# Reordering of the tensor, vector, scalar and GpSimd schedules in a two-layer convolutional attention kernel, with a dedicated operand for the clock-warming matmuls

A Trainium2 kernel in raw Bass, reviewed for correctness before it was run.

## The reference

~~~python
import numpy as np
import jax
import jax.numpy as jnp
def _softmax(x, axis=-1):
    return jax.nn.softmax(x, axis=axis)
def _gelu(x):
    return jax.nn.gelu(x, approximate=True)
def _silu(x):
    return jax.nn.silu(x)
def _sigmoid(x):
    return jax.nn.sigmoid(x)
def _layernorm(x, axis=-1, eps=1e-05):
    m = jnp.mean(x, axis=axis, keepdims=True)
    v = jnp.var(x, axis=axis, keepdims=True)
    return (x - m) / jnp.sqrt(v + eps)
def _scatter_add(tgt, idx, src, axis=0):
    return tgt.at[idx].add(src)
def _segment_sum(src, seg, n):
    return jax.ops.segment_sum(src, seg, n)
kernel_name = 'mk_conv_preact_d2_conv_nchw512_r4_0ec2b3'
def setup_inputs(seed: int=0):
    np.random.seed(seed)
    _w = jnp.asarray
    def _rec_inputs():
        import jax
        import jax.numpy as jnp
        _gk = jax.random.key(seed)
        x = -0.0003929 + 0.9999 * jax.random.normal(jax.random.fold_in(_gk, 1), (8, 128, 16, 16), jnp.float32)
        return x
    x = _rec_inputs()
    def _L0_conv_setup():
        import jax, jax.numpy as jnp
        import numpy as np
        KERNEL = 3
        DILATIONS = (1, 2, 4, 8)
        NUM_HEADS = 8
        def _unfold3x3(x, dil):
            B, d, H, W = x.shape
            p = dil * (KERNEL - 1) // 2
            xp = jnp.pad(x, ((0, 0), (0, 0), (p, p), (p, p)))
            patches = [xp[:, :, i * dil:i * dil + H, j * dil:j * dil + W] for i in range(KERNEL) for j in range(KERNEL)]
            return jnp.stack(patches, axis=2)
        def _dilate_attention(q, k, v, dil, heads):
            B, d, H, W = q.shape
            hd = d // heads
            scale = hd ** (-0.5)
            N = H * W
            kk = KERNEL * KERNEL
            qh = q.reshape(B, heads, hd, N)
            kp = _unfold3x3(k, dil).reshape(B, heads, hd, kk, N)
            vp = _unfold3x3(v, dil).reshape(B, heads, hd, kk, N)
            attn = jnp.einsum('bhdn,bhdkn->bhnk', qh, kp) * scale
            attn = jax.nn.softmax(attn, axis=-1)
            out = jnp.einsum('bhnk,bhdkn->bnhd', attn, vp)
            return out.reshape(B, H, W, d)
        key = jax.random.key(seed)
        k1, k2, k3 = jax.random.split(key, 3)
        dim = 128
        B, H, W = (8, 16, 16)
        x = jax.random.normal(k1, (B, dim, H, W), dtype=jnp.float32)
        w_qkv = jax.random.normal(k2, (3 * dim, dim), dtype=jnp.float32) * dim ** (-0.5)
        w_gate = jax.random.normal(k3, (len(DILATIONS), dim), dtype=jnp.float32) * dim ** (-0.5)
        b_gate = jnp.zeros((len(DILATIONS),), dtype=jnp.float32)
        return {'x': x, 'w_qkv': w_qkv, 'w_gate': w_gate, 'b_gate': b_gate}
    _L0_conv_all = _L0_conv_setup()
    _L0_conv_in = {k: v for k, v in _L0_conv_all.items() if k in ('w_qkv', 'w_gate', 'b_gate')}
    del _L0_conv_all
    def _L1_conv_setup():
        import jax, jax.numpy as jnp
        import numpy as np
        INC = 128
        OUC = 128
        DIM_1H = 32
        NUM_HS = INC // DIM_1H
        key = jax.random.key(seed)
        k1, k2, k3, k4, k5 = jax.random.split(key, 5)
        embedx = jax.random.normal(k1, (16, INC, 16, 16), dtype=jnp.float32)
        W_qkv = jax.random.normal(k2, (OUC, INC), dtype=jnp.float32) * INC ** (-0.5)
        b_qkv = jax.random.normal(k3, (OUC,), dtype=jnp.float32) * 0.02
        W_proj = jax.random.normal(k4, (OUC, INC), dtype=jnp.float32) * INC ** (-0.5)
        b_proj = jax.random.normal(k5, (OUC,), dtype=jnp.float32) * 0.02
        return {'embedx': embedx, 'W_qkv': W_qkv, 'b_qkv': b_qkv, 'W_proj': W_proj, 'b_proj': b_proj}
    _L1_conv_all = _L1_conv_setup()
    _L1_conv_in = {k: v for k, v in _L1_conv_all.items() if k in ('W_qkv', 'b_qkv', 'W_proj', 'b_proj')}
    del _L1_conv_all
    return {'x': x, 'L0_conv_w_qkv': _L0_conv_in['w_qkv'], 'L0_conv_w_gate': _L0_conv_in['w_gate'], 'L0_conv_b_gate': _L0_conv_in['b_gate'], 'L1_conv_W_qkv': _L1_conv_in['W_qkv'], 'L1_conv_b_qkv': _L1_conv_in['b_qkv'], 'L1_conv_W_proj': _L1_conv_in['W_proj'], 'L1_conv_b_proj': _L1_conv_in['b_proj']}
def reference(x, L0_conv_w_qkv, L0_conv_w_gate, L0_conv_b_gate, L1_conv_W_qkv, L1_conv_b_qkv, L1_conv_W_proj, L1_conv_b_proj):
    import jax
    import jax.numpy as jnp
    def _L0_conv_ref(x, w_qkv, w_gate, b_gate):
        import jax, jax.numpy as jnp
        import numpy as np
        KERNEL = 3
        DILATIONS = (1, 2, 4, 8)
        NUM_HEADS = 8
        def _unfold3x3(x, dil):
            B, d, H, W = x.shape
            p = dil * (KERNEL - 1) // 2
            xp = jnp.pad(x, ((0, 0), (0, 0), (p, p), (p, p)))
            patches = [xp[:, :, i * dil:i * dil + H, j * dil:j * dil + W] for i in range(KERNEL) for j in range(KERNEL)]
            return jnp.stack(patches, axis=2)
        def _dilate_attention(q, k, v, dil, heads):
            B, d, H, W = q.shape
            hd = d // heads
            scale = hd ** (-0.5)
            N = H * W
            kk = KERNEL * KERNEL
            qh = q.reshape(B, heads, hd, N)
            kp = _unfold3x3(k, dil).reshape(B, heads, hd, kk, N)
            vp = _unfold3x3(v, dil).reshape(B, heads, hd, kk, N)
            attn = jnp.einsum('bhdn,bhdkn->bhnk', qh, kp) * scale
            attn = jax.nn.softmax(attn, axis=-1)
            out = jnp.einsum('bhnk,bhdkn->bnhd', attn, vp)
            return out.reshape(B, H, W, d)
        B, C, H, W = x.shape
        nd = len(DILATIONS)
        bd = C // nd
        hpb = NUM_HEADS // nd
        qkv = jnp.einsum('bchw,oc->bohw', x, w_qkv)
        qkv = qkv.reshape(B, 3, nd, bd, H, W)
        outs = []
        for i, dil in enumerate(DILATIONS):
            q, k, v = (qkv[:, 0, i], qkv[:, 1, i], qkv[:, 2, i])
            o = _dilate_attention(q, k, v, dil, hpb)
            outs.append(jnp.transpose(o, (0, 3, 1, 2)))
        pooled = x.mean(axis=(2, 3))
        gate = jax.nn.softmax(pooled @ w_gate.T + b_gate, axis=-1)
        out = jnp.concatenate([outs[i] * gate[:, i][:, None, None, None] for i in range(nd)], axis=1)
        return out
    def _L1_conv_ref(embedx, W_qkv, b_qkv, W_proj, b_proj):
        import jax, jax.numpy as jnp
        import numpy as np
        INC = 128
        OUC = 128
        DIM_1H = 32
        NUM_HS = INC // DIM_1H
        b, c, h, w = embedx.shape
        hw = h * w
        p = jnp.einsum('oc,bchw->bohw', W_qkv, embedx) + b_qkv[None, :, None, None]
        ph = p.reshape(b, NUM_HS, DIM_1H, hw)
        q = ph
        k = ph
        v = ph
        scale = hw ** (-0.5)
        att = jnp.einsum('bhdn,bhen->bhde', q, k) * scale
        att = jax.nn.softmax(att, axis=-1)
        out = jnp.einsum('bhde,bhen->bhdn', att, v).reshape(b, c, h, w)
        out = jnp.einsum('oc,bchw->bohw', W_proj, out) + b_proj[None, :, None, None]
        return out
    def _gn(v, G=32, eps=1e-05):
        B_, C_, H_, W_ = v.shape
        g = v.reshape(B_, G, C_ // G, H_, W_)
        m = jnp.mean(g, axis=(2, 3, 4), keepdims=True)
        s = jnp.var(g, axis=(2, 3, 4), keepdims=True)
        return ((g - m) / jnp.sqrt(s + eps)).reshape(v.shape)
    def _ln_c(v, eps=1e-06):
        m = jnp.mean(v, axis=1, keepdims=True)
        s = jnp.var(v, axis=1, keepdims=True)
        return (v - m) / jnp.sqrt(s + eps)
    def _ln_t(v, eps=1e-05):
        m = jnp.mean(v, axis=-1, keepdims=True)
        s = jnp.var(v, axis=-1, keepdims=True)
        return (v - m) / jnp.sqrt(s + eps)
    def _to_tokens(v):
        B_, C_, H_, W_ = v.shape
        return v.reshape(B_, C_, H_ * W_).transpose(0, 2, 1)
    def _from_tokens(t, like):
        B_, C_, H_, W_ = like.shape
        return t.transpose(0, 2, 1).reshape(B_, C_, H_, W_)
    x = x + _L0_conv_ref(_gn(x), L0_conv_w_qkv, L0_conv_w_gate, L0_conv_b_gate)
    x = x + _L1_conv_ref(_gn(x), L1_conv_W_qkv, L1_conv_b_qkv, L1_conv_W_proj, L1_conv_b_proj)
    return x
_drawn_inputs = setup_inputs
def setup_inputs(seed=0):
    import zlib
    import numpy as np
    out = dict(_drawn_inputs(seed))
    spreads = {'L0_conv_b_gate': (0.0, 0.543)}
    factors = {'L0_conv_w_gate': 8.0, 'L1_conv_b_qkv': 4.119, 'L1_conv_b_proj': 3.984}
    for name, (base, spread) in spreads.items():
        noise = np.random.default_rng([zlib.crc32(name.encode()), seed]).standard_normal(out[name].shape)
        drawn = base * np.exp(spread * noise) if base else spread * noise
        out[name] = jnp.asarray(drawn.astype(out[name].dtype))
    for name, factor in factors.items():
        out[name] = (out[name] * factor).astype(out[name].dtype)
    return out
~~~

## The kernel before

This version passed the check below.

Parts that the change does not touch are left out, as marked.

~~~python
from contextlib import ExitStack
import concourse.bass as bass
from concourse import mybir
P = 128
B, H, W = 8, 16, 16
N = H * W
DIL = (1, 2, 4, 8)
ND = len(DIL)
CD = P // ND
HEADS = 2
HD = CD // HEADS
KK = 9
PHASES = 2
SLOTS = B // PHASES
QP = N // 4
QR = H // 4
GC = 4
H1 = 4
HD1 = P // H1
PAD = [d if d < 4 else 0 for d in DIL]
ROWS = [H + 2 * p for p in PAD]
EPS = 1e-5
SCALE0 = float(HD) ** -0.5
SCALE1 = float(N) ** -0.5
CENTRE_FIRST = (1, 0, 2)
GB = 2
GROUPS = B // GB
NORM_ON_ACT = (4, 1, 3, 5, 7)
X_PIECES = ((0,), (2,), (4,), (6,), (1, 3), (5, 7))
ARRIVAL = (0, 2, 6, 4, 1, 3, 5, 7)
NORMS_ON_DVE = ((2, 0), (3, 0), (3, 1))
NORMS_ON_ACT = ((0, 0), (0, 1), (1, 0), (1, 1), (2, 1))
PT_ON_DVE = ((2, 0), (2, 1))
PT_ON_ACT = ((0, 0), (0, 1), (1, 0), (1, 1), (3, 0), (3, 1))
MT_ON_DVE = ((0, 0), (3, 1))
MT_ON_ACT = ((0, 1), (1, 0), (1, 1), (2, 0), (2, 1), (3, 0))
POOL_SUMS = (ND, 2)
RSQRT_AFTER = ((1, 0, 4), (1, 1, 0))
F32 = mybir.dt.float32
ALU = mybir.AluOpType
ACT = mybir.ActivationFunctionType
AX = mybir.AxisListType
W_QKV, W_GATE, W_1T, W_PT, W_B1, W_BP, W_BG, W_END = 0, 384, 388, 516, 644, 645, 646, 650
C_ID, C_GRP, C_RED, C_DIL, C_END = 0, 128, 256, 384, 388
def columns(d, ci):
    co = (ci - 1) * d
    return max(0, -co), min(W, W - co), co
def pieces(s):
    d = DIL[s]
    if PAD[s]:
# ... lines 51 to 61 left out
ADDS = len(additions(0))
ADD_NEEDS = (1, 2, 2, 2, 3, 3, 3, 3)
# ... lines 64 to 71 left out
def build(nc, x, wpack, consts, selc, out):
    with ExitStack() as ctx:
        def sb(name, shape, dtype=F32):
            return ctx.enter_context(nc.sbuf_tensor(name, shape, dtype))
        def sem(name):
            return ctx.enter_context(nc.semaphore(name))
        xt = sb("xt", [P, B, N])
        xn = sb("xn", [P, B, N])
        wp = sb("wp", [P, W_END])
# ... lines 81 to 90 left out
        smax = sb("smax", [P, QP])
        ssum = sb("ssum", [P, QP])
        srec = sb("srec", [P, QP])
        sums = sb("sums", [P, B, 2])
        sums1 = sb("sums1", [P, B, 2])
        gst = sb("gst", [P, B, 2])
        gsq = sb("gsq", [P, B])
        gvar = sb("gvar", [P, B])
        mhalf = sb("mhalf", [P, B])
        rstd = sb("rstd", [P, B])
        nbias = sb("nbias", [P, B])
        warm = sb("warm", [P, 1])
        pooled = sb("pooled", [P, B])
        pexp = sb("pexp", [P, PHASES, P])
        glog = sb("glog", [P, PHASES, ND])
        gsh = sb("gsh", [P, PHASES, ND])
        gex = sb("gex", [P, PHASES, ND])
        gpick = sb("gpick", [P, PHASES, ND])
        gmax = sb("gmax", [P, PHASES])
        minus = sb("minus", [P, 1])
        per_n = sb("per_n", [P, 1])
        signs = sb("signs", [P, 2])
        gtwo = sb("gtwo", [P, PHASES, ND // 2])
        gsum = sb("gsum", [P, PHASES])
        grec = sb("grec", [P, PHASES])
# ... lines 116 to 124 left out
        arec = sb("arec", [P, GROUPS, GB])
        anorm = sb("anorm", [P, GROUPS, GB, HD1])
        mT = sb("mT", [P, GROUPS, GB, P])
        p1 = sb("p1", [P, GROUPS, GB, N])
        ps = ctx.enter_context(nc.psum_tensor("ps", [P, 8, 512], F32))
        SC = (4, 6)
        ST = 7
        PROJ_BANKS = (0, 1, 6)
        VALUE_BANKS = (4, 5)
        IDLE_BANK = 5
        BANK = (4, 6, 0, 2)
        HALF = 512 // 2
        Q_AT = {(0, 0): 512 * 5, (0, 1): 512 * 2, (0, 2): 512 * 3, (1, 0): 512 * 2, (1, 1): 512 * 3}
        DVE_PRODUCTS = list(Q_AT)
        POOL_PRODUCTS = [(0, 3), (1, 2), (1, 3)]
        SUM_ORDER = [(0, 0), (0, 1), (0, 3), (0, 2), (1, 0), (1, 2), (1, 1), (1, 3)]
        x_loaded = [sem(f"x_loaded{i}") for i in range(len(X_PIECES))]
        w_loaded = sem("w_loaded")
        rest_loaded = sem("rest_loaded")
        red_loaded = sem("red_loaded")
        id_loaded = sem("id_loaded")
        grp_loaded = sem("grp_loaded")
        sel_zeroed = sem("sel_zeroed")
        sel_loaded = sem("sel_loaded")
        halo_zeroed = sem("halo_zeroed")
        dve_settled = sem("dve_settled")
        cells_set = sem("cells_set")
        sum_ready = sem("sum_ready")
        square_ready = sem("square_ready")
        gstats_ready = sem("gstats_ready")
        nbias_ready = sem("nbias_ready")
        var_ready = sem("var_ready")
        rstd_ready = sem("rstd_ready")
        pool_settled = sem("pool_settled")
        xn_ready = sem("xn_ready")
        xn_act_ready = sem("xn_act_ready")
        pexp_ready = sem("pexp_ready")
        glog_ready = sem("glog_ready")
        gate_ready = sem("gate_ready")
        gshift_ready = sem("gshift_ready")
        gexp_ready = sem("gexp_ready")
        proj_ready = sem("proj_ready")
        proj_copied = sem("proj_copied")
        q_ready = sem("q_ready")
        qk_ready = sem("qk_ready")
        pool_qk_ready = sem("pool_qk_ready")
        scores_ready = sem("scores_ready")
# ... lines 172 to 191 left out
        mT_dve_copied = sem("mT_dve_copied")
        p1_ready = sem("p1_ready")
        p1_copied = sem("p1_copied")
        fin_ready = sem("fin_ready")
        out_ready = sem("out_ready")
        out_stored = sem("out_stored")
        ident = cs[:, C_ID:C_ID + P]
        def group(g):
            first = PHASES * GB * (g % 2) + g // 2
            return slice(first, first + PHASES * (GB - 1) + 1, PHASES)
        def batch(g, i):
            return group(g).start + PHASES * i
        tiles = [(1, 0, 0), (1, 3, 0), (0, 3, 0), (1, 1, 0), (1, 2, 0), (2, 0, 0), (2, 1, 0)]
        tiles += [(1, 0, 1), (1, 2, 1), (0, 2, 1), (1, 3, 1), (0, 3, 1), (1, 1, 1)]
        EARLY = len(tiles)
        tiles += [(2, 2, 0), (2, 3, 0)] + [(2, s, 1) for s in range(ND)]
        def copied_by(kind, s, ph):
            return tiles.index((kind, s, ph)) + 1
        def copy_source(n):
            if n < EARLY:
                return 512 * PROJ_BANKS[n % len(PROJ_BANKS)]
            pair, half = divmod(n - EARLY, 2)
            return 512 * VALUE_BANKS[pair % 2] + HALF * half
        def summed(ph, s):
            return SUM_ORDER.index((ph, s)) + 1
        def query_operands(ph, s, ci):
            c0, c1, co = columns(DIL[s], ci)
            in_psum = (ph, s) in Q_AT
            first = Q_AT[ph, s] if in_psum else (s * PHASES + ph) * N
            for n, ri, dri, r0, dr, a0, da, rows in pieces(s):
                o = view(qk[s], (3 * ci + ri) * N + r0 * W + c0, [[dri * N + dr * W, n], [W, rows], [1, c1 - c0]])
# ... lines 223 to 228 left out
        def piece_of(b):
            return [b in piece for piece in X_PIECES].index(True)
        LAST_UNIT = ND - 1
        def of_phase(ph):
# ... lines 233 to 244 left out
        def _(sp):
            xv = x.rearrange("b c n -> c b n")
            def load_x(i):
                bs = x_slice(i)
                sp.dma_start(xt[:, bs, :], xv[:, bs, :]).then_inc(x_loaded[i], 16)
            load_x(0)
            sp.dma_start(cs[:, C_GRP:C_GRP + P], consts[:, C_GRP:C_GRP + P]).then_inc(grp_loaded, 16)
# ... lines 252 to 268 left out
        def _(pool):
# ... lines 270 to 287 left out
            for ph in range(PHASES):
                bs = of_phase(ph)
                rsqrt(ph, bs)
                pool.wait_ge(rstd_ready, ph + 1)
                nc.gpsimd.tensor_tensor(nbias[:, bs], gst[:, bs, 0], rstd[:, bs], ALU.mult).then_inc(nbias_ready, 1)
            def multiply_qk(ph, s):
                pool.wait_ge(proj_copied, max(copied_by(0, s, ph), copied_by(1, s, ph)))
                if ph:
                    pool.wait_ge(scores_ready, summed(0, s))
                for ci in range(3):
                    for o, a, b in query_operands(ph, s, ci):
                        last = nc.gpsimd.tensor_tensor(o, a, b, ALU.mult)
                last.then_inc(pool_qk_ready, 1)
            multiply_qk(0, 3)
            pool.wait_ge(nbias_ready, PHASES)
            link(nc.gpsimd.tensor_tensor(pooled[:], sums[:, :, 0], view(per_n, 0, [[0, B]]), ALU.mult))
            link(nc.gpsimd.tensor_tensor(pooled[:], pooled[:], rstd[:], ALU.mult))
            link(nc.gpsimd.tensor_tensor(pooled[:], pooled[:], nbias[:], ALU.add))
            for ph in range(PHASES):
                dst = pexp[:, ph, :].rearrange("p (i j h) -> p i j h", j=SLOTS, h=HEADS)
                nc.gpsimd.tensor_copy(dst, view(pooled, ph, [[0, P // (SLOTS * HEADS)], [PHASES, SLOTS], [0, HEADS]])
                                      ).then_inc(pexp_ready, 1)
            multiply_qk(1, 2)
            pool.wait_ge(gexp_ready, 1)
            pool.wait_ge(red_loaded, 16)
            nc.gpsimd.tensor_tensor(gpick[:], gex[:], view(cs, C_DIL, [[0, PHASES], [1, ND]]), ALU.mult)
            link(nc.gpsimd.tensor_tensor(gtwo[:], gex[:, :, 0:2], gex[:, :, 2:4], ALU.add))
            link(nc.gpsimd.tensor_tensor(gsum[:], gtwo[:, :, 0], gtwo[:, :, 1], ALU.add))
            link(nc.gpsimd.tensor_tensor(grec[:], gsum[:], view(minus, 0, [[0, PHASES]]), ALU.pow))
            link(nc.gpsimd.tensor_tensor(gpick[:, :, 0:2], gpick[:, :, 0:2], gpick[:, :, 2:4], ALU.add))
            link(nc.gpsimd.tensor_tensor(gsel[:], gpick[:, :, 0], gpick[:, :, 1], ALU.add))
            nc.gpsimd.tensor_tensor(gate[:], gsel[:], grec[:], ALU.mult).then_inc(gate_ready, 1)
            multiply_qk(1, 3)
            base = 0
            for ph in range(PHASES):
                for s in range(POOL_SUMS[ph]):
                    for n, (target, slot, after) in enumerate(additions(s)):
# ... lines 325 to 330 left out
                        nc.gpsimd.tensor_tensor(o, a, b, ALU.add).then_inc(added, 1)
                        if (ph, s, n) in RSQRT_AFTER:
                            g = RSQRT_AFTER.index((ph, s, n))
                            rsqrt(PHASES + g, group(g))
                    base += ADDS
            for g in range(len(RSQRT_AFTER), GROUPS):
                rsqrt(PHASES + g, group(g))
        @block.scalar
        def _(act):
            xv = x.rearrange("b c n -> c b n")
            for i in (1, 3):
                bs = x_slice(i)
                act.dma_start(xt[:, bs, :], xv[:, bs, :]).then_inc(x_loaded[i], 16)
            act.wait_ge(cells_set, 1)
            nc.scalar.activation(warm[:], mhalf[:, 0:1], ACT.Exp)
            def square_sum(n):
                b = ARRIVAL[n]
                act.wait_ge(x_loaded[piece_of(b)], 16)
                nc.scalar.activation(xn1[:, b // GB, b % GB, :], xt[:, b, :], ACT.Square,
                                     accum_out=sums[:, b, 1:2]).then_inc(square_ready, 1)
            def first_norm(b):
                act.wait_ge(nbias_ready, b % PHASES + 1)
                nc.scalar.activation(xn[:, b, :], xt[:, b, :], ACT.Identity, bias=nbias[:, b:b + 1],
                                     scale=rstd[:, b:b + 1]).then_inc(xn_act_ready, 1)
            def copy_tile(n):
                kind, s, ph = tiles[n]
                if n == 0:
                    act.wait_ge(halo_zeroed, 1)
                act.wait_ge(proj_ready, n + 1 if n < EARLY else n + 2 - (n - EARLY) % 2)
                src = view(ps, copy_source(n), [[1, N]])
                if kind == 0:
                    nc.scalar.copy(q[:, s, ph, :], src).then_inc(proj_copied, 1)
                else:
                    dst = (k, v)[kind - 1][s][:, ph, PAD[s]:PAD[s] + H, :]
                    nc.scalar.copy(dst, src.rearrange("p (r c) -> p r c", c=W)).then_inc(proj_copied, 1)
            def gate_exp():
                act.wait_ge(gshift_ready, 1)
# ... lines 368 to 383 left out
            def copy_projection(g, i):
                act.wait_ge(p1_ready, GB * g + i + 1)
                nc.scalar.activation(p1[:, g, i, :], ps[:, BANK[g] + i, 0:N], ACT.Identity,
                                     bias=wp[:, W_B1:W_B1 + 1]).then_inc(p1_copied, 1)
            def copy_pT(g, i):
                act.wait_ge(pT_ready, GB * g + i + 1)
                nc.scalar.copy(pT[:, g, 2 * i:2 * i + 2, :].rearrange("p a n -> p (a n)"),
                               ps[:, BANK[g] + i, 0:N]).then_inc(pT_copied, 1)
            def attention_exp(g):
                act.wait_ge(ashift_ready, g + 1)
                nc.scalar.activation(aex[:, g], ash[:, g], ACT.Exp, scale=SCALE1).then_inc(aexp_ready, 1)
            def copy_fused(g, i):
                act.wait_ge(mT_ready, GB * g + i + 1)
                nc.scalar.copy(mT[:, g, i, :], ps[:, BANK[g] + i, 0:P]).then_inc(mT_copied, 1)
            for n in range(5):
                square_sum(n)
            first_norm(4)
            for n in range(5, 7):
                square_sum(n)
            copy_tile(0)
            square_sum(7)
            for n in range(1, 4):
                copy_tile(n)
            first_norm(1)
            first_norm(3)
            copy_tile(4)
            first_norm(5)
            first_norm(7)
            for n in range(5, 10):
                copy_tile(n)
            gate_exp()
            for n in range(10, 12):
                copy_tile(n)
            softmax_exp(0)
            for n in range(12, EARLY + 2):
                copy_tile(n)
            softmax_exp(1)
            for n in range(EARLY + 2, len(tiles)):
                copy_tile(n)
            squares(0)
            squares(1)
            for i in range(2):
                norm(0, i)
            for i in range(2):
                norm(1, i)
            for i in range(2):
                copy_projection(0, i)
# ... lines 431 to 449 left out
            copy_pT(3, 1)
            attention_exp(3)
            for i in range(2):
                copy_fused(2, i)
            copy_fused(3, 0)
        @block.vector
        def _(dve):
            settled = [0]
            def link(ins):
                settled[0] += 1
                ins.then_inc(dve_settled, 1)
                dve.wait_ge(dve_settled, settled[0])
            link(nc.vector.memset(signs[:, 0:1], -1.0))
            link(nc.vector.memset(signs[:, 1:2], 1.0))
            t = qk[0][:].rearrange("p (a i) (r c) -> p a (i r) c", i=3, c=W)
            nc.vector.memset(t[:, 0, :, 0:DIL[0]], 0.0)
            link(nc.vector.memset(t[:, 2, :, W - DIL[0]:W], 0.0))
            def norm_variance(n, bs, bank):
                dve.wait_ge(gstats_ready, n + 1)
                count = len(range(B)[bs])
                link(nc.vector.tensor_tensor(gst[:, bs, :], ps[:, bank, 0:2 * count].rearrange("p (b t) -> p b t", t=2),
                                             view(signs, 0, [[0, count], [1, 2]]), ALU.mult))
                link(nc.vector.tensor_tensor(gsq[:, bs], gst[:, bs, 0], gst[:, bs, 0], ALU.mult))
                nc.vector.scalar_tensor_tensor(out=gvar[:, bs], in0=gst[:, bs, 1], scalar=EPS, in1=gsq[:, bs],
                                               op0=ALU.add, op1=ALU.subtract).then_inc(var_ready, 1)
# ... lines 475 to 477 left out
            def first_variance(ph):
                norm_variance(ph, of_phase(ph), ST)
            def second_variance(g):
                norm_variance(PHASES + g, group(g), BANK[g])
            def second_norm_bias(g):
                norm_bias(PHASES + g, group(g))
            def channel_sum(n):
                b = ARRIVAL[n]
                dve.wait_ge(x_loaded[piece_of(b)], 16)
                nc.vector.tensor_reduce(sums[:, b, 0:1], xt[:, b, :], AX.X, ALU.add).then_inc(sum_ready, 1)
            def first_norm(b):
                dve.wait_ge(rstd_ready, b % PHASES + 1)
                nc.vector.tensor_scalar(xn[:, b, :], xt[:, b, :], gst[:, b, 0:1], rstd[:, b:b + 1],
                                        ALU.add, ALU.mult).then_inc(xn_ready, 1)
            def gate_shift():
                dve.wait_ge(glog_ready, 1)
                dve.wait_ge(rest_loaded, 16)
# ... lines 495 to 497 left out
                nc.vector.tensor_tensor(gsh[:], glog[:], view(gmax, 0, [[1, PHASES], [0, ND]]),
                                        ALU.subtract).then_inc(gshift_ready, 1)
            def multiply_qk(ph, s, ci):
                if ci == 0:
                    dve.wait_ge(proj_copied, copied_by(1, s, ph))
                    dve.wait_ge(q_ready, DVE_PRODUCTS.index((ph, s)) + 1)
                if ph and ci == 0:
                    dve.wait_ge(scores_ready, summed(0, s))
                for o, a, b in query_operands(ph, s, ci):
                    last = nc.vector.tensor_tensor(o, a, b, ALU.mult)
                if ci == 2:
                    last.then_inc(qk_ready, 1)
            def softmax_shift(ph):
                dve.wait_ge(scores_ready, ND * (ph + 1))
# ... lines 512 to 517 left out
            def softmax_divide(ph):
# ... lines 519 to 522 left out
                nc.vector.scalar_tensor_tensor(out=prob[:, ph, :, :], in0=view(ps, 512 * SC[ph], [[QP, KK], [1, QP]]),
                                               scalar=gate[:, ph:ph + 1], in1=view(srec, 0, [[0, KK], [1, QP]]),
                                               op0=ALU.mult, op1=ALU.mult).then_inc(prob_ready, 1)
            def multiply_pv(ph, s, chunk):
                ci = CENTRE_FIRST[chunk]
                c = 12 * ph + 3 * s + chunk
                if chunk == 0:
                    dve.wait_ge(proj_copied, copied_by(2, s, ph))
                dve.wait_ge(spread_ready, c + 1)
                if ph and chunk == 0:
# ... lines 533 to 552 left out
            def add_last_column():
                s, middle = LAST_UNIT, 7
                dve.wait_ge(pv_ready, 12 * PHASES)
                for n, ri in enumerate((0, 2)):
# ... lines 557 to 561 left out
                    nc.vector.tensor_tensor(o, o, a, ALU.add).then_inc(last_added, 1)
            def first_residual(g):
                for i in range(GB):
                    dve.wait_ge(restored, GB * g + i + 1)
                    b = batch(g, i)
                    nc.vector.scalar_tensor_tensor(out=x1[:, b, :], in0=ps[:, BANK[g] + i, 0:N], scalar=1.0,
                                                   in1=xt[:, b, :], op0=ALU.mult, op1=ALU.add,
                                                   accum_out=sums1[:, b, 0:1]).then_inc(sum_ready, 1)
            def attention_shift(g):
                dve.wait_ge(att_ready, g + 1)
                att = ps[:, BANK[g]:BANK[g] + GB, 0:HD1]
                link(nc.vector.tensor_reduce(amax[:, g], att, AX.X, ALU.max))
                nc.vector.tensor_tensor(ash[:, g], att, view(amax, GB * g, [[1, GB], [0, HD1]]),
# ... lines 575 to 581 left out
            def copy_pT(g, i):
                dve.wait_ge(pT_ready, GB * g + i + 1)
                nc.vector.tensor_copy(pT[:, g, 2 * i:2 * i + 2, :].rearrange("p a n -> p (a n)"),
                                      ps[:, BANK[g] + i, 0:N]).then_inc(pT_dve_copied, 1)
            def copy_fused(g, i):
                dve.wait_ge(mT_ready, GB * g + i + 1)
                nc.vector.tensor_copy(mT[:, g, i, :], ps[:, BANK[g] + i, 0:P]).then_inc(mT_dve_copied, 1)
            def second_residual(g, i):
                dve.wait_ge(fin_ready, GB * g + i + 1)
                b = batch(g, i)
                nc.vector.scalar_tensor_tensor(out=x1[:, b, :], in0=ps[:, BANK[g] + i, 0:N],
                                               scalar=wp[:, W_BP:W_BP + 1], in1=x1[:, b, :], op0=ALU.add,
                                               op1=ALU.add).then_inc(out_ready, 1)
# ... lines 595 to 600 left out
                channel_sum(n)
            first_variance(0)
            first_norm(0)
            first_norm(2)
            first_norm(6)
            for n in range(4, 8):
                channel_sum(n)
            multiply_qk(0, 0, 0)
            first_variance(1)
            for i in range(1, 3):
                multiply_qk(0, 0, i)
            for i in range(3):
                multiply_qk(0, 1, i)
            for i in range(3):
                multiply_qk(0, 2, i)
            for i in range(2):
                multiply_qk(1, 0, i)
            gate_shift()
            multiply_qk(1, 0, 2)
            softmax_shift(0)
            softmax_divide(0)
            for i in range(3):
                multiply_qk(1, 1, i)
            for i in range(3):
                multiply_pv(0, 0, i)
            for i in range(2):
                multiply_pv(0, 1, i)
            softmax_shift(1)
            multiply_pv(0, 1, 2)
            softmax_divide(1)
            for s in range(2, ND):
                for i in range(3):
                    multiply_pv(0, s, i)
            for s in range(2):
                for i in range(3):
                    multiply_pv(1, s, i)
            for i in range(2):
                multiply_pv(1, 2, i)
            first_residual(0)
            multiply_pv(1, 2, 2)
            first_residual(1)
            multiply_pv(1, 3, 0)
            second_variance(0)
            multiply_pv(1, 3, 1)
            second_variance(1)
            multiply_pv(1, 3, 2)
            add_neighbours(1, 2)
            second_norm_bias(0)
            second_norm_bias(1)
            add_last_column()
            attention_shift(0)
            attention_shift(1)
            attention_divide(0)
            first_residual(2)
            first_residual(3)
            copy_fused(0, 0)
            second_variance(2)
            attention_divide(1)
            second_variance(3)
            second_norm_bias(2)
            norm(2, 0)
            second_norm_bias(3)
# ... lines 663 to 673 left out
            second_residual(1, 1)
            for i in range(2):
                second_residual(2, i)
            copy_fused(3, 1)
            for i in range(2):
                second_residual(3, i)
        @block.tensor
        def _(pe):
            def mm(o, w, m, start=True, stop=True):
                return nc.tensor.matmul(o, w, m, start=start, stop=stop)
            def keep_clock(n, bank=IDLE_BANK):
                for _ in range(n):
                    mm(ps[:, bank, 0:P], xt[:, 0, 0:P], xt[:, 0, 0:P])
            def first_stats(ph):
                if ph == 0:
                    pe.wait_ge(grp_loaded, 16)
                else:
                    pe.wait_ge(var_ready, ph)
                pe.wait_ge(sum_ready, SLOTS * (ph + 1))
                pe.wait_ge(square_ready, SLOTS * (ph + 1))
                mm(ps[:, ST, 0:2 * SLOTS].rearrange("p (j t) -> p j t", t=2), cs[:, C_GRP:C_GRP + P],
                   sums[:, of_phase(ph), :]).then_inc(gstats_ready, 1)
            def project_to(at, kind, s, ph):
                w0 = W_QKV + P * kind + CD * s
                for j in range(SLOTS):
                    last = mm(view(ps, at, [[1, N]], 32 * j, 32), wp[:, w0:w0 + CD], xn[:, PHASES * j + ph, :])
                return last
            def wait_norms(ph):
                for j in range(SLOTS):
                    b = PHASES * j + ph
                    every = [PHASES * i + h for h in range(PHASES) for i in range(SLOTS)]
                    same = [x for x in every if (x in NORM_ON_ACT) == (b in NORM_ON_ACT)]
                    pe.wait_ge(xn_act_ready if b in NORM_ON_ACT else xn_ready, same.index(b) + 1)
            def project(n):
                if n >= EARLY:
                    pe.wait_ge(prob_ready, 1)
                    if n >= EARLY + 4:
                        pe.wait_ge(proj_copied, EARLY + 2)
                elif n >= len(PROJ_BANKS):
                    pe.wait_ge(proj_copied, n - len(PROJ_BANKS) + 1)
                project_to(copy_source(n), *tiles[n]).then_inc(proj_ready, 1)
            def project_query(ph, s):
                if ph:
                    pe.wait_ge(qk_ready, DVE_PRODUCTS.index((0, s + 1)) + 1)
                project_to(Q_AT[ph, s], 0, s, ph).then_inc(q_ready, 1)
            def gate_logits():
                pe.wait_ge(pexp_ready, PHASES)
                pe.wait_ge(var_ready, PHASES)
                for ph in range(PHASES):
                    last = mm(ps[:, ST, 32 + ND * ph:32 + ND * ph + ND], pexp[:, ph, :], wp[:, W_GATE:W_GATE + ND])
                last.then_inc(glog_ready, 1)
            def sum_scores(ph, s):
                if s == 0 and ph:
                    pe.wait_ge(proj_copied, EARLY)
                    pe.wait_ge(gshift_ready, 1)
                if s == 0 and ph == 0:
                    pe.wait_ge(red_loaded, 16)
                if (ph, s) in DVE_PRODUCTS:
                    pe.wait_ge(qk_ready, DVE_PRODUCTS.index((ph, s)) + 1)
                else:
                    pe.wait_ge(pool_qk_ready, POOL_PRODUCTS.index((ph, s)) + 1)
                final = summed(ph, s) == ND * (ph + 1)
                w = cs[:, C_RED + 32 * s:C_RED + 32 * s + 32]
                for ci, n in ((0, 2), (2, 1)) if s == 0 else ((0, 1), (1, 1), (2, 1)):
                    c0, c1, _ = columns(DIL[s], ci) if s else (0, W, 0)
                    for j in range(4):
# ... lines 740 to 745 left out
                        m = view(qk[s], (3 * ci + i0) * N + QP * j + c0, dims(3 * N, N))
                        last = mm(o, w, m, start=(s == 0), stop=(final and ci > 0))
                last.then_inc(scores_ready, 1)
            def spread(ph, s, chunk):
                ci = CENTRE_FIRST[chunk]
                c = 12 * ph + 3 * s + chunk
                if c % 12 == 0:
                    pe.wait_ge(prob_ready, ph + 1)
                if c == 0:
                    pe.wait_ge(sel_loaded, 64)
                    pe.wait_ge(proj_copied, EARLY)
                if c == 1:
                    pe.wait_ge(qk_ready, len(DVE_PRODUCTS))
                if c >= 2:
                    pe.wait_ge(pv_ready, c - 1)
# ... lines 761 to 768 left out
                last.then_inc(spread_ready, 1)
            def restore(g):
                if g == 0:
                    pe.wait_ge(added, ADDS * POOL_SUMS[0])
                    pe.wait_ge(prob_ready, PHASES)
                    pe.wait_ge(proj_copied, len(tiles))
                    pe.wait_ge(id_loaded, 16)
                for i in range(GB):
# ... lines 777 to 801 left out
            def group_stats(g):
                pe.wait_ge(sum_ready, B + GB * (g + 1))
                pe.wait_ge(square_ready, B + GB * (g + 1))
                mm(ps[:, BANK[g], 0:2 * GB].rearrange("p (i t) -> p i t", t=2), cs[:, C_GRP:C_GRP + P],
                   sums1[:, group(g), :]).then_inc(gstats_ready, 1)
            def project_second(g, i):
                if (g, i) in NORMS_ON_DVE:
                    pe.wait_ge(xn1_ready, NORMS_ON_DVE.index((g, i)) + 1)
                else:
                    pe.wait_ge(xn1_act_ready, NORMS_ON_ACT.index((g, i)) + 1)
                pe.wait_ge(rest_loaded, 16)
                mm(ps[:, BANK[g] + i, 0:N], wp[:, W_1T:W_1T + P], xn1[:, g, i, :]).then_inc(p1_ready, 1)
            def transpose(g, i):
                pe.wait_ge(p1_copied, GB * g + i + 1)
                for t in range(2):
                    last = nc.tensor.transpose(ps[:, BANK[g] + i, P * t:P * t + P],
                                               p1[:, g, i, P * t:P * t + P], ident)
                last.then_inc(pT_ready, 1)
            def attention(g):
                for i in range(GB):
                    if (g, i) in PT_ON_DVE:
                        pe.wait_ge(pT_dve_copied, PT_ON_DVE.index((g, i)) + 1)
                    else:
                        pe.wait_ge(pT_copied, PT_ON_ACT.index((g, i)) + 1)
                    for t in range(2):
                        for h in range(H1):
                            w = pT[:, g, 2 * i + t, HD1 * h:HD1 * h + HD1]
                            last = mm(ps[32 * h:32 * h + 32, BANK[g] + i, 0:HD1], w, w,
                                      start=(t == 0), stop=(t == 1))
                last.then_inc(att_ready, 1)
            def fuse(g, i):
                pe.wait_ge(anorm_ready, g + 1)
                for h in range(H1):
                    rows = slice(HD1 * h, HD1 * h + HD1)
                    last = mm(ps[rows, BANK[g] + i, 0:P], anorm[rows, g, i, :], wp[rows, W_PT:W_PT + P])
                last.then_inc(mT_ready, 1)
            def finish(g, i):
                if (g, i) in MT_ON_DVE:
                    pe.wait_ge(mT_dve_copied, MT_ON_DVE.index((g, i)) + 1)
                else:
                    pe.wait_ge(mT_copied, MT_ON_ACT.index((g, i)) + 1)
                mm(ps[:, BANK[g] + i, 0:N], mT[:, g, i, :], p1[:, g, i, :]).then_inc(fin_ready, 1)
            pe.wait_ge(x_loaded[0], 16)
            keep_clock(4)
            first_stats(0)
            keep_clock(5)
            pe.wait_ge(w_loaded, 16)
            wait_norms(0)
            project(0)
            project_query(0, 0)
            for n in range(1, 3):
                project(n)
            first_stats(1)
            project(3)
            project_query(0, 1)
            project(4)
            project_query(0, 2)
            sum_scores(0, 0)
            for n in range(5, 7):
                project(n)
            wait_norms(1)
            project(7)
            sum_scores(0, 1)
            project_query(1, 0)
            for n in range(8, 10):
                project(n)
            gate_logits()
            sum_scores(0, 3)
            sum_scores(0, 2)
            for n in range(10, 13):
                project(n)
            project_query(1, 1)
            sum_scores(1, 0)
            sum_scores(1, 2)
            spread(0, 0, 0)
            for n in range(EARLY, EARLY + 2):
                project(n)
            spread(0, 0, 1)
            spread(0, 0, 2)
            spread(0, 1, 0)
            sum_scores(1, 1)
            spread(0, 1, 1)
            sum_scores(1, 3)
            spread(0, 1, 2)
            for n in range(EARLY + 2, EARLY + 4):
                project(n)
            spread(0, 2, 0)
            for n in range(EARLY + 4, EARLY + 6):
                project(n)
            for i in range(1, 3):
                spread(0, 2, i)
            for i in range(3):
                spread(0, 3, i)
            for s in range(2):
                for i in range(3):
                    spread(1, s, i)
            for i in range(2):
                spread(1, 2, i)
            restore(0)
            spread(1, 2, 2)
            restore(1)
            for i in range(2):
                spread(1, 3, i)
            group_stats(0)
            spread(1, 3, 2)
            group_stats(1)
            keep_clock(3, BANK[1] + 1)
            for i in range(2):
                project_second(0, i)
            for i in range(2):
                project_second(1, i)
            for i in range(2):
                transpose(0, i)
            transpose(1, 0)
            attention(0)
            transpose(1, 1)
            attention(1)
            sum_second()
            for i in range(2):
                fuse(0, i)
            pe.wait_ge(ashift_ready, 2)
            keep_clock(2, BANK[1] + 1)
            group_stats(2)
            finish(0, 0)
            keep_clock(2, BANK[1] + 1)
            group_stats(3)
            finish(0, 1)
            keep_clock(1, BANK[1] + 1)
            for i in range(2):
                fuse(1, i)
# ... lines 932 to 951 left out
def kernel(**inputs):
# ... lines 953 to 977 left out
    args = [nc.dram_tensor(n, a.shape, mybir.dt.from_np(a.dtype), kind="ExternalInput").ap() for n, a in arrays.items()]
    out = nc.dram_tensor("out_dram", (B, P, N), F32, kind="ExternalOutput").ap()
# ... lines 980 to 983 left out
~~~

## The change

The change reorders query projections, score sums and projection tiles so that dilation unit 2 is handled before unit 1. Gate logits move earlier, and tile `(2, 1, 0)` becomes the last early projection, filling a gap between two score sums. In the second half, residuals, statistics and the second layer's projections are interleaved earlier with the last spread and product chunks. The clock-warming matmuls read a memset tile `idle`, so they no longer wait for the first input piece, and a few more of them keep the tensor engine warm.

~~~diff
--- before.py
+++ after.py
@@ -34,9 +34,9 @@
 PT_ON_ACT = ((0, 0), (0, 1), (1, 0), (1, 1), (3, 0), (3, 1))
 MT_ON_DVE = ((0, 0), (3, 1))
 MT_ON_ACT = ((0, 1), (1, 0), (1, 1), (2, 0), (2, 1), (3, 0))
 POOL_SUMS = (ND, 2)
-RSQRT_AFTER = ((1, 0, 4), (1, 1, 0))
+RSQRT_AFTER = ((1, 0, 7), (1, 1, 2))
 F32 = mybir.dt.float32
 ALU = mybir.AluOpType
 ACT = mybir.ActivationFunctionType
 AX = mybir.AxisListType
@@ -99,8 +99,9 @@
         mhalf = sb("mhalf", [P, B])
         rstd = sb("rstd", [P, B])
         nbias = sb("nbias", [P, B])
         warm = sb("warm", [P, 1])
+        idle = sb("idle", [P, P])
         pooled = sb("pooled", [P, B])
         pexp = sb("pexp", [P, PHASES, P])
         glog = sb("glog", [P, PHASES, ND])
         gsh = sb("gsh", [P, PHASES, ND])
@@ -133,12 +134,12 @@
         VALUE_BANKS = (4, 5)
         IDLE_BANK = 5
         BANK = (4, 6, 0, 2)
         HALF = 512 // 2
-        Q_AT = {(0, 0): 512 * 5, (0, 1): 512 * 2, (0, 2): 512 * 3, (1, 0): 512 * 2, (1, 1): 512 * 3}
+        Q_AT = {(0, 0): 512 * 5, (0, 2): 512 * 3, (0, 1): 512 * 2, (1, 0): 512 * 3, (1, 1): 512 * 2}
         DVE_PRODUCTS = list(Q_AT)
         POOL_PRODUCTS = [(0, 3), (1, 2), (1, 3)]
-        SUM_ORDER = [(0, 0), (0, 1), (0, 3), (0, 2), (1, 0), (1, 2), (1, 1), (1, 3)]
+        SUM_ORDER = [(0, 0), (0, 2), (0, 1), (0, 3), (1, 0), (1, 2), (1, 1), (1, 3)]
         x_loaded = [sem(f"x_loaded{i}") for i in range(len(X_PIECES))]
         w_loaded = sem("w_loaded")
         rest_loaded = sem("rest_loaded")
         red_loaded = sem("red_loaded")
@@ -148,8 +149,9 @@
         sel_loaded = sem("sel_loaded")
         halo_zeroed = sem("halo_zeroed")
         dve_settled = sem("dve_settled")
         cells_set = sem("cells_set")
+        idle_set = sem("idle_set")
         sum_ready = sem("sum_ready")
         square_ready = sem("square_ready")
         gstats_ready = sem("gstats_ready")
         nbias_ready = sem("nbias_ready")
@@ -200,10 +202,10 @@
             first = PHASES * GB * (g % 2) + g // 2
             return slice(first, first + PHASES * (GB - 1) + 1, PHASES)
         def batch(g, i):
             return group(g).start + PHASES * i
-        tiles = [(1, 0, 0), (1, 3, 0), (0, 3, 0), (1, 1, 0), (1, 2, 0), (2, 0, 0), (2, 1, 0)]
-        tiles += [(1, 0, 1), (1, 2, 1), (0, 2, 1), (1, 3, 1), (0, 3, 1), (1, 1, 1)]
+        tiles = [(1, 0, 0), (1, 3, 0), (0, 3, 0), (1, 2, 0), (1, 1, 0), (2, 0, 0), (1, 2, 1), (0, 2, 1), (1, 0, 1)]
+        tiles += [(1, 3, 1), (0, 3, 1), (1, 1, 1), (2, 1, 0)]
         EARLY = len(tiles)
         tiles += [(2, 2, 0), (2, 3, 0)] + [(2, s, 1) for s in range(ND)]
         def copied_by(kind, s, ph):
             return tiles.index((kind, s, ph)) + 1
@@ -297,17 +299,17 @@
                 for ci in range(3):
                     for o, a, b in query_operands(ph, s, ci):
                         last = nc.gpsimd.tensor_tensor(o, a, b, ALU.mult)
                 last.then_inc(pool_qk_ready, 1)
-            multiply_qk(0, 3)
             pool.wait_ge(nbias_ready, PHASES)
             link(nc.gpsimd.tensor_tensor(pooled[:], sums[:, :, 0], view(per_n, 0, [[0, B]]), ALU.mult))
             link(nc.gpsimd.tensor_tensor(pooled[:], pooled[:], rstd[:], ALU.mult))
             link(nc.gpsimd.tensor_tensor(pooled[:], pooled[:], nbias[:], ALU.add))
             for ph in range(PHASES):
                 dst = pexp[:, ph, :].rearrange("p (i j h) -> p i j h", j=SLOTS, h=HEADS)
                 nc.gpsimd.tensor_copy(dst, view(pooled, ph, [[0, P // (SLOTS * HEADS)], [PHASES, SLOTS], [0, HEADS]])
                                       ).then_inc(pexp_ready, 1)
+            multiply_qk(0, 3)
             multiply_qk(1, 2)
             pool.wait_ge(gexp_ready, 1)
             pool.wait_ge(red_loaded, 16)
             nc.gpsimd.tensor_tensor(gpick[:], gex[:], view(cs, C_DIL, [[0, PHASES], [1, ND]]), ALU.mult)
@@ -408,15 +410,15 @@
             first_norm(3)
             copy_tile(4)
             first_norm(5)
             first_norm(7)
-            for n in range(5, 10):
+            for n in range(5, 9):
                 copy_tile(n)
             gate_exp()
-            for n in range(10, 12):
+            for n in range(9, 11):
                 copy_tile(n)
             softmax_exp(0)
-            for n in range(12, EARLY + 2):
+            for n in range(11, EARLY + 2):
                 copy_tile(n)
             softmax_exp(1)
             for n in range(EARLY + 2, len(tiles)):
                 copy_tile(n)
@@ -458,8 +460,9 @@
             def link(ins):
                 settled[0] += 1
                 ins.then_inc(dve_settled, 1)
                 dve.wait_ge(dve_settled, settled[0])
+            nc.vector.memset(idle[:], 1.0).then_inc(idle_set, 1)
             link(nc.vector.memset(signs[:, 0:1], -1.0))
             link(nc.vector.memset(signs[:, 1:2], 1.0))
             t = qk[0][:].rearrange("p (a i) (r c) -> p a (i r) c", i=3, c=W)
             nc.vector.memset(t[:, 0, :, 0:DIL[0]], 0.0)
@@ -609,18 +612,18 @@
             first_variance(1)
             for i in range(1, 3):
                 multiply_qk(0, 0, i)
             for i in range(3):
+                multiply_qk(0, 2, i)
+            for i in range(3):
                 multiply_qk(0, 1, i)
+            gate_shift()
             for i in range(3):
-                multiply_qk(0, 2, i)
-            for i in range(2):
                 multiply_qk(1, 0, i)
-            gate_shift()
-            multiply_qk(1, 0, 2)
             softmax_shift(0)
+            multiply_qk(1, 1, 0)
             softmax_divide(0)
-            for i in range(3):
+            for i in range(1, 3):
                 multiply_qk(1, 1, i)
             for i in range(3):
                 multiply_pv(0, 0, i)
             for i in range(2):
@@ -633,21 +636,21 @@
                     multiply_pv(0, s, i)
             for s in range(2):
                 for i in range(3):
                     multiply_pv(1, s, i)
-            for i in range(2):
-                multiply_pv(1, 2, i)
+            multiply_pv(1, 2, 0)
             first_residual(0)
+            multiply_pv(1, 2, 1)
+            first_residual(1)
             multiply_pv(1, 2, 2)
-            first_residual(1)
+            second_variance(0)
             multiply_pv(1, 3, 0)
-            second_variance(0)
-            multiply_pv(1, 3, 1)
             second_variance(1)
-            multiply_pv(1, 3, 2)
             add_neighbours(1, 2)
             second_norm_bias(0)
             second_norm_bias(1)
+            for i in range(1, 3):
+                multiply_pv(1, 3, i)
             add_last_column()
             attention_shift(0)
             attention_shift(1)
             attention_divide(0)
@@ -682,9 +685,9 @@
             def mm(o, w, m, start=True, stop=True):
                 return nc.tensor.matmul(o, w, m, start=start, stop=stop)
             def keep_clock(n, bank=IDLE_BANK):
                 for _ in range(n):
-                    mm(ps[:, bank, 0:P], xt[:, 0, 0:P], xt[:, 0, 0:P])
+                    mm(ps[:, bank, 0:P], idle[:], idle[:])
             def first_stats(ph):
                 if ph == 0:
                     pe.wait_ge(grp_loaded, 16)
                 else:
@@ -713,9 +716,9 @@
                     pe.wait_ge(proj_copied, n - len(PROJ_BANKS) + 1)
                 project_to(copy_source(n), *tiles[n]).then_inc(proj_ready, 1)
             def project_query(ph, s):
                 if ph:
-                    pe.wait_ge(qk_ready, DVE_PRODUCTS.index((0, s + 1)) + 1)
+                    pe.wait_ge(qk_ready, DVE_PRODUCTS.index((0, 2 - s)) + 1)
                 project_to(Q_AT[ph, s], 0, s, ph).then_inc(q_ready, 1)
             def gate_logits():
                 pe.wait_ge(pexp_ready, PHASES)
                 pe.wait_ge(var_ready, PHASES)
@@ -840,39 +843,38 @@
                     pe.wait_ge(mT_dve_copied, MT_ON_DVE.index((g, i)) + 1)
                 else:
                     pe.wait_ge(mT_copied, MT_ON_ACT.index((g, i)) + 1)
                 mm(ps[:, BANK[g] + i, 0:N], mT[:, g, i, :], p1[:, g, i, :]).then_inc(fin_ready, 1)
-            pe.wait_ge(x_loaded[0], 16)
-            keep_clock(4)
+            pe.wait_ge(idle_set, 1)
+            keep_clock(7)
             first_stats(0)
-            keep_clock(5)
+            keep_clock(6)
             pe.wait_ge(w_loaded, 16)
             wait_norms(0)
             project(0)
             project_query(0, 0)
             for n in range(1, 3):
                 project(n)
             first_stats(1)
             project(3)
+            project_query(0, 2)
+            project(4)
             project_query(0, 1)
-            project(4)
-            project_query(0, 2)
             sum_scores(0, 0)
-            for n in range(5, 7):
+            project(5)
+            gate_logits()
+            sum_scores(0, 2)
+            wait_norms(1)
+            for n in range(6, 9):
                 project(n)
-            wait_norms(1)
-            project(7)
+            project_query(1, 0)
             sum_scores(0, 1)
-            project_query(1, 0)
-            for n in range(8, 10):
-                project(n)
-            gate_logits()
             sum_scores(0, 3)
-            sum_scores(0, 2)
-            for n in range(10, 13):
+            for n in range(9, 12):
                 project(n)
             project_query(1, 1)
             sum_scores(1, 0)
+            project(12)
             sum_scores(1, 2)
             spread(0, 0, 0)
             for n in range(EARLY, EARLY + 2):
                 project(n)
@@ -887,30 +889,33 @@
                 project(n)
             spread(0, 2, 0)
             for n in range(EARLY + 4, EARLY + 6):
                 project(n)
-            for i in range(1, 3):
-                spread(0, 2, i)
+            spread(0, 2, 1)
+            pe.wait_ge(proj_copied, EARLY + 4)
+            keep_clock(2)
+            spread(0, 2, 2)
             for i in range(3):
                 spread(0, 3, i)
+            keep_clock(2)
             for s in range(2):
                 for i in range(3):
                     spread(1, s, i)
-            for i in range(2):
-                spread(1, 2, i)
+            spread(1, 2, 0)
             restore(0)
+            spread(1, 2, 1)
+            restore(1)
             spread(1, 2, 2)
-            restore(1)
-            for i in range(2):
-                spread(1, 3, i)
             group_stats(0)
+            spread(1, 3, 0)
+            group_stats(1)
+            keep_clock(2, BANK[1] + 1)
+            spread(1, 3, 1)
+            for i in range(2):
+                project_second(0, i)
+            for i in range(2):
+                project_second(1, i)
             spread(1, 3, 2)
-            group_stats(1)
-            keep_clock(3, BANK[1] + 1)
-            for i in range(2):
-                project_second(0, i)
-            for i in range(2):
-                project_second(1, i)
             for i in range(2):
                 transpose(0, i)
             transpose(1, 0)
             attention(0)
~~~

## The check

The check is the build for the chip, then a run in the instruction-level simulator with its race detector on. The run must end, and the outputs must be finite and agree with the reference within bounds. The ways it can end:

A. it passes
B. a data race: two accesses to the same memory (SBUF, PSUM or DRAM) that nothing orders, a PSUM bank conflict among them
C. a semaphore race: a wait that different increments can meet, or an increment or clear that is not ordered with a wait and can change what the wait sees
D. deadlock or hang: instructions wait on each other for ever, whether the build finds the cycle, the simulator stops, or the run times out
E. NaN or inf turns up in an output or on the way
F. wrong values: finite, but they differ from the reference by more than the check allows
G. a read of memory that was never written or still holds another tile's data, or an access out of bounds
H. the build refuses the kernel: no space, an operand or instruction that the hardware rules do not allow, or a check of the builder such as low-precision accumulation
I. the chip stops the program with an error

## The review, before the run

The riskiest part is the new tensor-engine order, because its queue is in order and the waits inside the helper functions were written for the old order.

**Early projections and phase-1 scores (least trusted).**
- The new `tiles` has 9 + 4 entries before `EARLY = len(tiles)`, so `EARLY` is 13, as before. Early tiles are 0 to 12, and tile 12 is now `(2, 1, 0)`.
- The tensor queue now runs `for n in range(9, 12): project(n)`, `project_query(1, 1)`, `sum_scores(1, 0)`, `project(12)`.
- `sum_scores` is unchanged. For `s == 0 and ph` it executes `pe.wait_ge(proj_copied, EARLY)`, a wait for 13.
- In the code shown, `proj_copied` rises only in `copy_tile`, once per tile and in tile order. The 13th increment is the copy of tile 12.
- `copy_tile(12)` waits `proj_ready >= 13`, and the 13th `proj_ready` increment comes from `project(12)`.
- `project(12)` sits behind `sum_scores(1, 0)` in the same queue. At that wait `proj_ready` is at most 12, so `proj_copied` is at most 12.
- The cycle is: tensor waits for scalar's copy of tile 12, and scalar waits for tensor's projection of tile 12. Nothing else breaks it.
- The old order ran `range(10, 13)` before `sum_scores(1, 0)`, so 13 was reachable.
- The data hazard needs only 12. Phase-1 scores start in bank 6, and tile 11 is the last tile there (11 % 3 = 2). Tile 12 uses bank 0. The threshold was not lowered when the tile moved.

**Does anything fail before that point?**
- `idle`: the memset increments `idle_set`, and the tensor engine waits for it before `keep_clock(7)`. Safe.
- Query banks: `(1, 0)` reuses bank 3 after `(0, 2)`, and `(1, 1)` reuses bank 2 after `(0, 1)`. The wait `DVE_PRODUCTS.index((0, 2 - s)) + 1` gives 2 and 3. Safe.
- `q_ready` order on the tensor engine is (0,0), (0,2), (0,1), (1,0), (1,1), matching `DVE_PRODUCTS` and the vector order.
- `SUM_ORDER` matches the order of the `sum_scores` calls, and `(0, 3)` is last in phase 0.
- Bank 5 holds query `(0, 0)` and then the last three score blocks. `sum_scores(0, 0)` waits `qk_ready >= 1`, so the query has been consumed.
- `wait_norms(1)` precedes `project(6)`, the first phase-1 tile.
- `gate_logits` needs `pexp_ready` 2. The pool now makes `pexp` before `multiply_qk(0, 3)`, so there is no cycle there.
- Scalar reaches copies 5 to 8, `gate_exp`, 9 and 10, `softmax_exp(0)`, then 11. `gate_shift` and `softmax_shift(0)` precede `multiply_qk(1, 1, 0)` on the vector engine, so copy 11 is reachable. It then stops at copy 12.

**Later parts, on their own.**
- The extra bank-5 `keep_clock(2)` waits `proj_copied >= EARLY + 4`, which covers both value tiles in bank 5.
- Bank 7 after `group_stats(1)` is free, because `sum_ready` covers both residuals.
- `spread` c needs c - 1 products. The order 18 to 23 around `restore`, `group_stats` and `project_second` closes against the vector order. `add_neighbours(1, 2)` should need 21 products, and 22 have been issued by then; its body is not shown.
- `RSQRT_AFTER` names adds that exist (8 per unit, pool units 0 and 1 in phase 1), and their variances do not depend on later pool work.
- `idle` costs 512 bytes per partition and one semaphore, so space is an unlikely problem.
- No dtype or layout changes, and no new uninitialised read.

The run should stop with the tensor engine at `proj_copied >= 13`, scalar at `proj_ready >= 13`, and vector and pool stalled behind them.

A 3%, B 2%, C 1%, D 91%, E 0.5%, F 1%, G 0.5%, H 0.5%, I 0.5%

Forecast: D

## The result

The version deadlocked.

~~~text
DeadlockException: Deadlock detected!
simulate(): machine quiescent with 33 timeline(s) still parked — deadlock:
  core 0 I-154: parked on SemWait { wait: SyncWait { sync_type: semaphore, id: 141, ant_name: Some("pv_ready"), wait_mode: sem_ge_imm, wait_value: Some(1), wait_reg: None }, receive_overhead_ns: 35 }
  core 0 I-156: parked on DeviceAcquire { device: Engine { engine: Pool, component: WAIT_STAGE }, role: OTHER, parts: DeviceParts { mask: 65535, mode: 0 } }
  core 0 I-158: parked on DeviceAcquire { device: Engine { engine: Pool, component: WAIT_STAGE }, role: OTHER, parts: DeviceParts { mask: 65535, mode: 0 } }
  core 0 I-160: parked on DeviceAcquire { device: Engine { engine: Pool, component: WAIT_STAGE }, role: OTHER, parts: DeviceParts { mask: 65535, mode: 0 } }
  core 0 I-162: parked on DeviceAcquire { device: Engine { engine: Pool, component: WAIT_STAGE }, role: OTHER, parts: DeviceParts { mask: 65535, mode: 0 } }
  core 0 I-164: parked on DeviceAcquire { device: Engine { engine: Pool, component: WAIT_STAGE }, role: OTHER, parts: DeviceParts { mask: 65535, mode: 0 } }
  core 0 I-166: parked on DeviceAcquire { device: Engine { engine: Pool, component: WAIT_STAGE }, role: OTHER, parts: DeviceParts { mask: 65535, mode: 0 } }
  core 0 I-168: parked on DeviceAcquire { device: Engine { engine: Pool, component: WAIT_STAGE }, role: OTHER, parts: DeviceParts { mask: 65535, mode: 0 } }
  core 0 I-170: parked on DeviceAcquire { device: Engine { engine: Pool, component: WAIT_STAGE }, role: OTHER, parts: DeviceParts { mask: 65535, mode: 0 } }
  core 0 I-178: parked on DeviceAcquire { device: Engine { engine: Pool, component: ISSUE_QUEUE }, role: OTHER, parts: DeviceParts { mask: 65535, mode: 0 } }
  core 0 I-319: parked on SemWait { wait: SyncWait { sync_type: semaphore, id: 131, ant_name: Some("proj_ready"), wait_mode: sem_ge_imm, wait_value: Some(13), wait_reg: None }, receive_overhead_ns: 8 }
  core 0 I-321: parked on DeviceAcquire { device: Engine { engine: Activation, component: WAIT_STAGE }, role: OTHER, parts: DeviceParts { mask: 65535, mode: 0 } }
  core 0 I-323: parked on DeviceAcquire { device: Engine { engine: Activation, component: WAIT_STAGE }, role: OTHER, parts: DeviceParts { mask: 65535, mode: 0 } }
  core 0 I-325: parked on DeviceAcquire { device: Engine { engine: Activation, component: WAIT_STAGE }, role: OTHER, parts: DeviceParts { mask: 65535, mode: 0 } }
  core 0 I-327: parked on DeviceAcquire { device: Engine { engine: Activation, component: WAIT_STAGE }, role: O
~~~

## The repair

A later version passed the same check. Against the failing version:

~~~diff
--- before.py
+++ after.py
@@ -721,19 +721,19 @@
                 project_to(Q_AT[ph, s], 0, s, ph).then_inc(q_ready, 1)
             def gate_logits():
                 pe.wait_ge(pexp_ready, PHASES)
                 pe.wait_ge(var_ready, PHASES)
                 for ph in range(PHASES):
                     last = mm(ps[:, ST, 32 + ND * ph:32 + ND * ph + ND], pexp[:, ph, :], wp[:, W_GATE:W_GATE + ND])
                 last.then_inc(glog_ready, 1)
             def sum_scores(ph, s):
                 if s == 0 and ph:
-                    pe.wait_ge(proj_copied, EARLY)
+                    pe.wait_ge(proj_copied, copied_by(1, 1, 1))
                     pe.wait_ge(gshift_ready, 1)
                 if s == 0 and ph == 0:
                     pe.wait_ge(red_loaded, 16)
                 if (ph, s) in DVE_PRODUCTS:
                     pe.wait_ge(qk_ready, DVE_PRODUCTS.index((ph, s)) + 1)
                 else:
                     pe.wait_ge(pool_qk_ready, POOL_PRODUCTS.index((ph, s)) + 1)
                 final = summed(ph, s) == ND * (ph + 1)
                 w = cs[:, C_RED + 32 * s:C_RED + 32 * s + 32]
~~~

## Why

The fault is a wait threshold that stayed the same while the tile it counts moved behind the wait in the tensor engine's own queue.

**Code order on the tensor engine.** The changed block runs `for n in range(9, 12): project(n)`, then `project_query(1, 1)`, then `sum_scores(1, 0)`, then `project(12)`. For `(1, 0)`, `sum_scores` executes `pe.wait_ge(proj_copied, EARLY)`. The new `tiles` list has 9 + 4 entries at that point, so the wait is for 13.

**Code order on the scalar engine.** After `softmax_exp(0)` comes `for n in range(11, EARLY + 2): copy_tile(n)`. The first trip is n = 11 and the second is n = 12. `copy_tile(12)` waits `proj_ready >= n + 1`, which is 13, and only afterwards gives the 13th `proj_copied`.

**The cycle.**
- The 13th `proj_ready` comes from `project(12)`, since each `project` adds one and they run in tile order.
- `project(12)` stands after the wait for `proj_copied >= 13`.
- That wait needs `copy_tile(12)`, which needs `project(12)`.

**The tool's lines.**
- I-319 is parked on `proj_ready` with `wait_value: Some(13)`, and instructions behind it are held at the Activation wait stage. Among the copies only n = 12 waits for 13: earlier tiles wait for n + 1 and later ones for 15 or more.
- Scalar has therefore passed its wait for tile 11, so `project(11)` finished. Tensor stands somewhere after it and before the end of `project(12)`.
- I-154 on Pool is parked on `pv_ready >= 1`. That fits the first product, `multiply_pv(0, 0, 0)`, which needs `spread_ready >= 1`. `spread(0, 0, 0)` comes after `project(12)` in the tensor queue.

In the version before, `range(10, 13)` ran ahead of `sum_scores(1, 0)`, and the last early tile was `(1, 1, 1)`. Waiting for `EARLY` was then reachable.

**The repair.** The only changed line replaces `EARLY` with `copied_by(1, 1, 1)`. That tile now has index 11, so the wait is for 12. The 12th copy depends on `project(11)`, which precedes the wait.

This cures the fault. The wait keeps phase-1 scores out of bank 6 (`SC = (4, 6)`) until the projections there have been copied. `copy_source` puts tile 11 in `PROJ_BANKS[2]`, bank 6, and tile 12 in `PROJ_BANKS[0]`, bank 0. Twelve copies therefore cover every early tile in bank 6. The repaired version passed with the race detector on. In the old tile order the same expression gives 13.

`spread(0, 0, 0)` still waits for `EARLY`, which is reachable because `project(12)` stands ahead of it in the tensor queue.

The `idle` operand, `RSQRT_AFTER`, the query banks, `SUM_ORDER`, the Pool reordering and the second-half interleaving are untouched by the repair and stayed in the passing version. Moving `project(12)` back ahead of `sum_scores(1, 0)` would also break the cycle (not run).

**Not settled.** The tool text is cut off before any tensor or vector entry, so tensor's parked wait is inferred from the code and from the one-line repair. The lines that raise `pv_ready` are left out.

## On a chip

The same hang should occur on a chip, because the cycle lies in the kernel's own semaphore waits and in-order queues and owes nothing to a checker rule. The Trainium skill's page "Debugging Trainium Hangs" names an unsatisfiable set of semaphore waits as a cause of kernel hangs. No chip run is shown.

## The review in hindsight

The review was right. The deciding step was to take the new tensor order line by line, put the unchanged `pe.wait_ge(proj_copied, EARLY)` inside `sum_scores(1, 0)`, and note that "`project(12)` sits behind `sum_scores(1, 0)` in the same queue".

It then gave numbers for both sides: 13 needed, 12 at most available. Its forecast of "scalar at `proj_ready >= 13`" is the printed line for I-319.

It also said that the bank hazard "needs only 12", since tile 11 is the last in bank 6 and tile 12 uses bank 0. The repair sets exactly that value. It checked as well that tensor and scalar could reach the cycle, by following scalar's copies 5 to 11 and the gate and softmax steps between them.

The evidence shows no real flaw in it. The stall it forecast for tensor and vector is consistent with the result, but no entry for either stands before the cut in the tool text.

## What to carry to other kernels

When a producing step moves later in an in-order engine queue, recheck every wait now ahead of it, including waits hidden in unchanged helpers. For each, count how many increments are possible without anything behind the wait.

A threshold written as a total, such as "all early tiles", carries an assumption about order. Work out which item is the last to use the memory being guarded, and name it, as `copied_by(1, 1, 1)` does. The number then follows that item when the list is reordered, but the guard may not: here a tile's bank comes from its position (`n % len(PROJ_BANKS)`), so after each reordering check again that the named tile's copy still comes no earlier than that of the last tile in the bank.
